# Re-division of PSUM banks between the pair products and the turn buffer, with the second MLP layer, `h2_sb` and weight staging moved to match

A Trainium2 kernel in raw Bass, reviewed for correctness before it was run.

## The reference

~~~python
import numpy as np
import jax
import jax.numpy as jnp
def _softmax(x, axis=-1):
    return jax.nn.softmax(x, axis=axis)
def _gelu(x):
    return jax.nn.gelu(x, approximate=True)
def _silu(x):
    return jax.nn.silu(x)
def _sigmoid(x):
    return jax.nn.sigmoid(x)
def _layernorm(x, axis=-1, eps=1e-05):
    m = jnp.mean(x, axis=axis, keepdims=True)
    v = jnp.var(x, axis=axis, keepdims=True)
    return (x - m) / jnp.sqrt(v + eps)
def _scatter_add(tgt, idx, src, axis=0):
    return tgt.at[idx].add(src)
def _segment_sum(src, seg, n):
    return jax.ops.segment_sum(src, seg, n)
kernel_name = 'mk_dlrm_tower_d1_rec_r8_250044'
def setup_inputs(seed: int=0):
    np.random.seed(seed)
    _w = jnp.asarray
    def _rec_inputs():
        import jax
        import jax.numpy as jnp
        _tk = jax.random.key(seed)
        dense_ctx = jax.random.normal(jax.random.fold_in(_tk, 190), (2048, 16), jnp.float32)
        ids = jnp.stack([jax.random.randint(jax.random.fold_in(_tk, 200 + f), (2048,), 0, v, jnp.int32) for f, v in enumerate([1250, 1250, 12500, 12500, 1000, 1250, 1000, 125000, 125000, 1250, 12500, 1000, 125000, 1250, 125000, 12500, 125000, 1000, 1250, 12500, 1000, 1250, 1250, 1000, 1250, 1250, 12500, 1000, 125000, 12500, 12500, 1000, 1250, 1000, 1250, 1000, 12500, 1000, 1250, 12500])], axis=1)
        tbl_0 = 0.05 * jax.random.normal(jax.random.fold_in(_tk, 500 + 0), (1250, 32), jnp.float32)
        tbl_1 = 0.05 * jax.random.normal(jax.random.fold_in(_tk, 500 + 1), (1250, 32), jnp.float32)
        tbl_2 = 0.05 * jax.random.normal(jax.random.fold_in(_tk, 500 + 2), (12500, 32), jnp.float32)
        tbl_3 = 0.05 * jax.random.normal(jax.random.fold_in(_tk, 500 + 3), (12500, 32), jnp.float32)
        tbl_4 = 0.05 * jax.random.normal(jax.random.fold_in(_tk, 500 + 4), (1000, 32), jnp.float32)
        tbl_5 = 0.05 * jax.random.normal(jax.random.fold_in(_tk, 500 + 5), (1250, 32), jnp.float32)
        tbl_6 = 0.05 * jax.random.normal(jax.random.fold_in(_tk, 500 + 6), (1000, 32), jnp.float32)
        tbl_7 = 0.05 * jax.random.normal(jax.random.fold_in(_tk, 500 + 7), (125000, 32), jnp.float32)
        tbl_8 = 0.05 * jax.random.normal(jax.random.fold_in(_tk, 500 + 8), (125000, 32), jnp.float32)
        tbl_9 = 0.05 * jax.random.normal(jax.random.fold_in(_tk, 500 + 9), (1250, 32), jnp.float32)
        tbl_10 = 0.05 * jax.random.normal(jax.random.fold_in(_tk, 500 + 10), (12500, 32), jnp.float32)
        tbl_11 = 0.05 * jax.random.normal(jax.random.fold_in(_tk, 500 + 11), (1000, 32), jnp.float32)
        tbl_12 = 0.05 * jax.random.normal(jax.random.fold_in(_tk, 500 + 12), (125000, 32), jnp.float32)
        tbl_13 = 0.05 * jax.random.normal(jax.random.fold_in(_tk, 500 + 13), (1250, 32), jnp.float32)
        tbl_14 = 0.05 * jax.random.normal(jax.random.fold_in(_tk, 500 + 14), (125000, 32), jnp.float32)
        tbl_15 = 0.05 * jax.random.normal(jax.random.fold_in(_tk, 500 + 15), (12500, 32), jnp.float32)
        tbl_16 = 0.05 * jax.random.normal(jax.random.fold_in(_tk, 500 + 16), (125000, 32), jnp.float32)
        tbl_17 = 0.05 * jax.random.normal(jax.random.fold_in(_tk, 500 + 17), (1000, 32), jnp.float32)
        tbl_18 = 0.05 * jax.random.normal(jax.random.fold_in(_tk, 500 + 18), (1250, 32), jnp.float32)
        tbl_19 = 0.05 * jax.random.normal(jax.random.fold_in(_tk, 500 + 19), (12500, 32), jnp.float32)
        tbl_20 = 0.05 * jax.random.normal(jax.random.fold_in(_tk, 500 + 20), (1000, 32), jnp.float32)
        tbl_21 = 0.05 * jax.random.normal(jax.random.fold_in(_tk, 500 + 21), (1250, 32), jnp.float32)
        tbl_22 = 0.05 * jax.random.normal(jax.random.fold_in(_tk, 500 + 22), (1250, 32), jnp.float32)
        tbl_23 = 0.05 * jax.random.normal(jax.random.fold_in(_tk, 500 + 23), (1000, 32), jnp.float32)
        tbl_24 = 0.05 * jax.random.normal(jax.random.fold_in(_tk, 500 + 24), (1250, 32), jnp.float32)
        tbl_25 = 0.05 * jax.random.normal(jax.random.fold_in(_tk, 500 + 25), (1250, 32), jnp.float32)
        tbl_26 = 0.05 * jax.random.normal(jax.random.fold_in(_tk, 500 + 26), (12500, 32), jnp.float32)
        tbl_27 = 0.05 * jax.random.normal(jax.random.fold_in(_tk, 500 + 27), (1000, 32), jnp.float32)
        tbl_28 = 0.05 * jax.random.normal(jax.random.fold_in(_tk, 500 + 28), (125000, 32), jnp.float32)
        tbl_29 = 0.05 * jax.random.normal(jax.random.fold_in(_tk, 500 + 29), (12500, 32), jnp.float32)
        tbl_30 = 0.05 * jax.random.normal(jax.random.fold_in(_tk, 500 + 30), (12500, 32), jnp.float32)
        tbl_31 = 0.05 * jax.random.normal(jax.random.fold_in(_tk, 500 + 31), (1000, 32), jnp.float32)
        tbl_32 = 0.05 * jax.random.normal(jax.random.fold_in(_tk, 500 + 32), (1250, 32), jnp.float32)
        tbl_33 = 0.05 * jax.random.normal(jax.random.fold_in(_tk, 500 + 33), (1000, 32), jnp.float32)
        tbl_34 = 0.05 * jax.random.normal(jax.random.fold_in(_tk, 500 + 34), (1250, 32), jnp.float32)
        tbl_35 = 0.05 * jax.random.normal(jax.random.fold_in(_tk, 500 + 35), (1000, 32), jnp.float32)
        tbl_36 = 0.05 * jax.random.normal(jax.random.fold_in(_tk, 500 + 36), (12500, 32), jnp.float32)
        tbl_37 = 0.05 * jax.random.normal(jax.random.fold_in(_tk, 500 + 37), (1000, 32), jnp.float32)
        tbl_38 = 0.05 * jax.random.normal(jax.random.fold_in(_tk, 500 + 38), (1250, 32), jnp.float32)
        tbl_39 = 0.05 * jax.random.normal(jax.random.fold_in(_tk, 500 + 39), (12500, 32), jnp.float32)
        _rk = jax.random.fold_in(_tk, 7)
        W_top1 = 0.0354441 * jax.random.normal(jax.random.fold_in(_tk, 801), (796, 512), jnp.float32)
        W_top2 = 0.0441942 * jax.random.normal(jax.random.fold_in(_tk, 802), (512, 256), jnp.float32)
        W_top3 = 0.0625 * jax.random.normal(jax.random.fold_in(_tk, 803), (256, 1), jnp.float32)
        b_top1 = jnp.zeros((512,), jnp.float32)
        b_top2 = jnp.zeros((256,), jnp.float32)
        return (dense_ctx, ids, tbl_0, tbl_1, tbl_2, tbl_3, tbl_4, tbl_5, tbl_6, tbl_7, tbl_8, tbl_9, tbl_10, tbl_11, tbl_12, tbl_13, tbl_14, tbl_15, tbl_16, tbl_17, tbl_18, tbl_19, tbl_20, tbl_21, tbl_22, tbl_23, tbl_24, tbl_25, tbl_26, tbl_27, tbl_28, tbl_29, tbl_30, tbl_31, tbl_32, tbl_33, tbl_34, tbl_35, tbl_36, tbl_37, tbl_38, tbl_39, W_top1, b_top1, W_top2, b_top2, W_top3)
    dense_ctx, ids, tbl_0, tbl_1, tbl_2, tbl_3, tbl_4, tbl_5, tbl_6, tbl_7, tbl_8, tbl_9, tbl_10, tbl_11, tbl_12, tbl_13, tbl_14, tbl_15, tbl_16, tbl_17, tbl_18, tbl_19, tbl_20, tbl_21, tbl_22, tbl_23, tbl_24, tbl_25, tbl_26, tbl_27, tbl_28, tbl_29, tbl_30, tbl_31, tbl_32, tbl_33, tbl_34, tbl_35, tbl_36, tbl_37, tbl_38, tbl_39, W_top1, b_top1, W_top2, b_top2, W_top3 = _rec_inputs()
    def _L0_rec_setup():
        import jax, jax.numpy as jnp
        import numpy as np
        NUM_FIELDS = 40
        _I_IDX, _J_IDX = np.triu_indices(NUM_FIELDS, k=1)
        key = jax.random.key(seed)
        k1, k2 = jax.random.split(key)
        batch, num_fields, embed_dim = (1024, NUM_FIELDS, 32)
        num_interactions = num_fields * (num_fields - 1) // 2
        embeddings = jax.random.normal(k1, (batch, num_fields, embed_dim), dtype=jnp.float32)
        W = jax.random.normal(k2, (num_interactions, embed_dim, embed_dim), dtype=jnp.float32)
        return {'embeddings': embeddings, 'W': W}
    _L0_rec_all = _L0_rec_setup()
    _L0_rec_in = {k: v for k, v in _L0_rec_all.items() if k in ('W',)}
    del _L0_rec_all
    return {'dense_ctx': dense_ctx, 'ids': ids, 'tbl_0': tbl_0, 'tbl_1': tbl_1, 'tbl_2': tbl_2, 'tbl_3': tbl_3, 'tbl_4': tbl_4, 'tbl_5': tbl_5, 'tbl_6': tbl_6, 'tbl_7': tbl_7, 'tbl_8': tbl_8, 'tbl_9': tbl_9, 'tbl_10': tbl_10, 'tbl_11': tbl_11, 'tbl_12': tbl_12, 'tbl_13': tbl_13, 'tbl_14': tbl_14, 'tbl_15': tbl_15, 'tbl_16': tbl_16, 'tbl_17': tbl_17, 'tbl_18': tbl_18, 'tbl_19': tbl_19, 'tbl_20': tbl_20, 'tbl_21': tbl_21, 'tbl_22': tbl_22, 'tbl_23': tbl_23, 'tbl_24': tbl_24, 'tbl_25': tbl_25, 'tbl_26': tbl_26, 'tbl_27': tbl_27, 'tbl_28': tbl_28, 'tbl_29': tbl_29, 'tbl_30': tbl_30, 'tbl_31': tbl_31, 'tbl_32': tbl_32, 'tbl_33': tbl_33, 'tbl_34': tbl_34, 'tbl_35': tbl_35, 'tbl_36': tbl_36, 'tbl_37': tbl_37, 'tbl_38': tbl_38, 'tbl_39': tbl_39, 'W_top1': W_top1, 'b_top1': b_top1, 'W_top2': W_top2, 'b_top2': b_top2, 'W_top3': W_top3, 'L0_rec_W': _L0_rec_in['W']}
def reference(dense_ctx, ids, tbl_0, tbl_1, tbl_2, tbl_3, tbl_4, tbl_5, tbl_6, tbl_7, tbl_8, tbl_9, tbl_10, tbl_11, tbl_12, tbl_13, tbl_14, tbl_15, tbl_16, tbl_17, tbl_18, tbl_19, tbl_20, tbl_21, tbl_22, tbl_23, tbl_24, tbl_25, tbl_26, tbl_27, tbl_28, tbl_29, tbl_30, tbl_31, tbl_32, tbl_33, tbl_34, tbl_35, tbl_36, tbl_37, tbl_38, tbl_39, W_top1, b_top1, W_top2, b_top2, W_top3, L0_rec_W):
    import jax
    import jax.numpy as jnp
    def _L0_rec_ref(embeddings, W):
        import jax, jax.numpy as jnp
        import numpy as np
        NUM_FIELDS = 40
        _I_IDX, _J_IDX = np.triu_indices(NUM_FIELDS, k=1)
        vi = embeddings[:, _I_IDX, :]
        vj = embeddings[:, _J_IDX, :]
        return jnp.einsum('bke,kef,bkf->bk', vi, W, vj)
    e = jnp.stack([tbl_0[ids[:, 0]], tbl_1[ids[:, 1]], tbl_2[ids[:, 2]], tbl_3[ids[:, 3]], tbl_4[ids[:, 4]], tbl_5[ids[:, 5]], tbl_6[ids[:, 6]], tbl_7[ids[:, 7]], tbl_8[ids[:, 8]], tbl_9[ids[:, 9]], tbl_10[ids[:, 10]], tbl_11[ids[:, 11]], tbl_12[ids[:, 12]], tbl_13[ids[:, 13]], tbl_14[ids[:, 14]], tbl_15[ids[:, 15]], tbl_16[ids[:, 16]], tbl_17[ids[:, 17]], tbl_18[ids[:, 18]], tbl_19[ids[:, 19]], tbl_20[ids[:, 20]], tbl_21[ids[:, 21]], tbl_22[ids[:, 22]], tbl_23[ids[:, 23]], tbl_24[ids[:, 24]], tbl_25[ids[:, 25]], tbl_26[ids[:, 26]], tbl_27[ids[:, 27]], tbl_28[ids[:, 28]], tbl_29[ids[:, 29]], tbl_30[ids[:, 30]], tbl_31[ids[:, 31]], tbl_32[ids[:, 32]], tbl_33[ids[:, 33]], tbl_34[ids[:, 34]], tbl_35[ids[:, 35]], tbl_36[ids[:, 36]], tbl_37[ids[:, 37]], tbl_38[ids[:, 38]], tbl_39[ids[:, 39]]], axis=1)
    z = _L0_rec_ref(e, L0_rec_W)
    z = z.reshape(z.shape[0], -1)
    h = jnp.concatenate([z, dense_ctx], axis=1)
    h = jnp.maximum(h @ W_top1 + b_top1, 0.0)
    h = jnp.maximum(h @ W_top2 + b_top2, 0.0)
    y = h @ W_top3
    return y
_drawn_inputs = setup_inputs
def setup_inputs(seed=0):
    import zlib
    import numpy as np
    out = dict(_drawn_inputs(seed))
    spreads = {'b_top1': (0.0, 0.1), 'b_top2': (0.0, 0.1)}
    factors = {}
    for name, (base, spread) in spreads.items():
        noise = np.random.default_rng([zlib.crc32(name.encode()), seed]).standard_normal(out[name].shape)
        drawn = base * np.exp(spread * noise) if base else spread * noise
        out[name] = jnp.asarray(drawn.astype(out[name].dtype))
    for name, factor in factors.items():
        out[name] = (out[name] * factor).astype(out[name].dtype)
    return out
~~~

## The kernel before

This version passed the check below.

~~~python
from contextlib import ExitStack
import concourse.bass as bass
from concourse import mybir
F32 = mybir.dt.float32
F32R = mybir.dt.float32r
I32 = mybir.dt.int32
U32 = mybir.dt.uint32
ALU = mybir.AluOpType
ACT = mybir.ActivationFunctionType
P = 128
BATCH, FIELDS, E, DENSE = 2048, 40, 32, 16
H1, H2 = 512, 256
B = 512
GROUPS = BATCH // B
ROW_TILES = B // P
FPC = P // E
CHUNKS = FIELDS // FPC
def first_field(c, c_i):
    return 1 if c_i == c else 0
UNITS = [(c, jj, c_i) for c in range(CHUNKS) for c_i in range(c + 1) for jj in range(first_field(c, c_i), FPC)]
N_UNITS = len(UNITS)
PAIRS = []
for _c in range(CHUNKS):
    for _ci in range(_c + 1):
        _n = UNITS.index((_c, first_field(_c, _ci), _ci))
        _left = FPC - first_field(_c, _ci)
        while _left:
            PAIRS.append((_n, min(2, _left)))
            _n, _left = _n + PAIRS[-1][1], _left - PAIRS[-1][1]
N_PAIRS = len(PAIRS)
SLOTS = 3
PAIRS_UP = -(-N_PAIRS // SLOTS) * SLOTS
Z_UNITS = P // FPC
TILE_PAIRS = [[]]
for _p, (_n, _count) in enumerate(PAIRS):
    if sum(PAIRS[q][1] for q in TILE_PAIRS[-1]) + _count > Z_UNITS:
        TILE_PAIRS.append([])
    TILE_PAIRS[-1].append(_p)
Z_TILES = len(TILE_PAIRS)
Z_LAST = Z_TILES - 1
TILE_STARTS = [tile[0] for tile in TILE_PAIRS]
TILE_ENDS = [tile[-1] for tile in TILE_PAIRS]
def z_place(n):
    t = sum(PAIRS[p][0] <= n for p in TILE_STARTS) - 1
    quads = 3 if t == Z_LAST else 4
    pos, quad = divmod(n - PAIRS[TILE_STARTS[t]][0], quads)
    assert pos < E // FPC
    return t, quad, pos
GATHER_SLOTS = 5
TURN_IDS = GATHER_SLOTS * FPC * ROW_TILES
FILLS = FPC + 1
GROUP_FILLS = CHUNKS * FILLS + 1
W_COLS = N_UNITS * P
W_PIECES = 10
PIECE = W_COLS // W_PIECES
STAGES = 3
def group_steps():
    steps = [("split", 0)] + [("fill", 0, f) for f in range(FILLS)]
    pair, waiting = 0, []
    for c in range(CHUNKS):
        for c_i in range(c + 1):
            if c + 1 < CHUNKS and c_i == max(0, c - FILLS):
                steps.append(("split", c + 1))
            mine = [pair, pair + 1]
            pair += 2
            steps += [("multiply", p) for p in mine]
            steps += [("add", p) for p in waiting]
            waiting = mine
            if c + 1 < CHUNKS:
                steps += [("fill", c + 1, f) for f in range(FILLS) if c_i == max(0, c - FILLS + 1 + f)]
    steps += [("add", p) for p in waiting]
    return steps
STEPS = group_steps()
def dlrm_kernel(nc, tables, ids, dense_t, w_int, w1, b1, w2, b2, w3, out):
    with ExitStack() as ctx:
        def sb(name, shape, dt=F32):
            return ctx.enter_context(nc.sbuf_tensor(name, shape, dt))
        def psum(name, shape):
            return ctx.enter_context(nc.psum_tensor(name, shape, F32))
        def sem(name):
            return ctx.enter_context(nc.semaphore(name))
        w_parts = sb("w_parts", [P, W_COLS], F32R)
        ej_parts = sb("ej_parts", [P, 2, FPC, B], F32R)
        e_t = sb("e_t", [P, CHUNKS, B])
        prod = sb("prod", [P, SLOTS, 2, B])
        z_t = sb("z_t", [P, Z_TILES, B])
        w1_sb = sb("w1_sb", [P, Z_TILES, H1])
        w2_sb = sb("w2_sb", [P, H1 // P, H2])
        w3_sb = sb("w3_sb", [P, H2 // P])
        b1_sb = sb("b1_sb", [P, H1 // P])
        b2_sb = sb("b2_sb", [P, H2 // P])
        rows = sb("rows", [P, GATHER_SLOTS, ROW_TILES * FPC, E])
        parts = sb("parts", [P, ROW_TILES * FPC, 2, 2, E], F32R)
        ids_all = sb("ids_all", [P, GROUPS * ROW_TILES * FIELDS], I32)
        ids_now = sb("ids_now", [P, ROW_TILES * FIELDS], I32)
        eye = sb("eye", [P, P])
        eye_r = sb("eye_r", [P, P], F32R)
        ones = sb("ones", [P, 2 * E - FPC])
        y_sb = sb("y_sb", [P, GROUPS * ROW_TILES])
        prod_flat = prod[:].rearrange("p s u b -> p (s u b)")
        h1_sb = prod_flat[:, 0:H1 // P * B].rearrange("p (m b) -> p m b", b=B)
        h2_sb = prod_flat[:, H1 // P * B:(H1 + H2) // P * B].rearrange("p (m b) -> p m b", b=B)
        y_rows = prod_flat[0:GROUPS * ROW_TILES, 0:P]
        stages = [prod_flat[:, 0:PIECE], z_t[:].rearrange("p t b -> p (t b)")[:, 0:PIECE],
                  e_t[:].rearrange("p c b -> p (c b)")[:, 0:PIECE]]
        u_ps = psum("u_ps", [P, 2 * SLOTS, B])
        z_ps = psum("z_ps", [P, B])
        turn_ps = psum("turn_ps", [P, B])
        s_ids = sem("s_ids")
        s_ids_now = sem("s_ids_now")
        s_blank = sem("s_blank")
        s_const = sem("s_const")
        s_ones_blank = sem("s_ones_blank")
        s_ones = sem("s_ones")
        s_eye_r = sem("s_eye_r")
        s_stage = [sem(f"s_stage{i}") for i in range(STAGES)]
        s_w_high = sem("s_w_high")
        s_w_split = sem("s_w_split")
        s_mlp_w = sem("s_mlp_w")
        s_z_blank = sem("s_z_blank")
        s_dense = sem("s_dense")
        s_rows = [sem(f"s_rows{i}") for i in range(GATHER_SLOTS)]
        s_slot_open = sem("s_slot_open")
        s_high = sem("s_high")
        s_low = sem("s_low")
        s_filled = sem("s_filled")
        s_drained = sem("s_drained")
        s_u = sem("s_u")
        s_prod = sem("s_prod")
        s_added = sem("s_added")
        s_z_out = sem("s_z_out")
        s_h1 = sem("s_h1")
        s_h1_relu = sem("s_h1_relu")
        s_h2 = sem("s_h2")
        s_h2_relu = sem("s_h2_relu")
        s_y_turned = sem("s_y_turned")
        s_y_rows = sem("s_y_rows")
        s_out = sem("s_out")
        N_M1, N_M2 = H1 // P, H2 // P
        block = ctx.enter_context(nc.Block())
        @block.sync
        def _(sp):
            sp.dma_start(ids_all[:], ids).then_inc(s_ids, 16)
            for q in range(W_PIECES):
                if q >= STAGES:
                    sp.wait_ge(s_w_split, q - STAGES + 1)
                for r in range(P // E):
                    sp.dma_start(stages[q % STAGES][E * r:E * r + E, :],
                                 w_int[:, PIECE * q:PIECE * (q + 1)]).then_inc(s_stage[q % STAGES], 16)
            sp.dma_start(w1_sb[:], w1).then_inc(s_mlp_w, 16)
            sp.dma_start(w2_sb[:], w2).then_inc(s_mlp_w, 16)
            sp.dma_start(w3_sb[:], w3).then_inc(s_mlp_w, 16)
            sp.dma_start(b1_sb[:], b1).then_inc(s_mlp_w, 16)
            sp.dma_start(b2_sb[:], b2).then_inc(s_mlp_w, 16)
            sp.wait_ge(s_z_blank, 1)
            dense_rows = z_t[3 * E:3 * E + DENSE, Z_LAST, :]
            sp.dma_start(dense_rows, dense_t[:, 0:B]).then_inc(s_dense, 16)
            with sp.Fori(1, GROUPS) as g:
                sp.wait_ge(s_h1, g * N_M1)
                sp.dma_start(dense_rows, dense_t[:, bass.ds(g * B, B)]).then_inc(s_dense, 16)
            sp.wait_ge(s_y_rows, 1)
            sp.dma_start(out, y_rows).then_inc(s_out, 16)
            sp.wait_ge(s_out, 16)
        @block.gpsimd
        def _(pool):
            pool.memset(eye[:], 0.0).then_inc(s_blank, 1)
            pool.wait_ge(s_blank, 1)
            pool.affine_select(out=eye[:], in_=eye[:], compare_op=ALU.not_equal, fill=1.0, base=0,
                               pattern=[[-1, P]], channel_multiplier=1).then_inc(s_const, 1)
            pool.wait_ge(s_ids, 16)
            with pool.Fori(0, GROUPS) as g:
                for c in range(CHUNKS):
                    turn, slot = divmod(c, GATHER_SLOTS)
                    if slot == 0:
                        pool.tensor_copy(ids_now[:, turn * TURN_IDS:(turn + 1) * TURN_IDS],
                                         ids_all[:, bass.ds(g * (ROW_TILES * FIELDS) + turn * TURN_IDS, TURN_IDS)]
                                         ).then_inc(s_ids_now, 1)
                        pool.wait_ge(s_ids_now, g * (CHUNKS // GATHER_SLOTS) + (turn + 1))
                    if c >= GATHER_SLOTS:
                        pool.wait_ge(s_filled, g * GROUP_FILLS + (GROUP_FILLS + (c - GATHER_SLOTS + 1) * FILLS))
                    else:
                        pool.wait_ge(s_filled, g * GROUP_FILLS + (c + CHUNKS - GATHER_SLOTS + 1) * FILLS)
                    pool.sem_inc(s_slot_open, 1)
                    for f in range(FPC):
                        for t in range(ROW_TILES):
                            at = (FPC * c + f) * ROW_TILES + t
                            pool.indirect_dma_start(
                                out=rows[:, slot, t * FPC + f, :], out_offset=None, in_=tables[FPC * c + f],
                                in_offset=bass.IndirectOffsetOnAxis(ap=ids_now[:, at:at + 1].bitcast(U32), axis=0),
                            ).then_inc(s_rows[slot], 16)
        @block.scalar
        def _(act):
            act.sem_inc(s_drained, 1)
            act.sem_inc(s_z_out, 1)
            act.wait_ge(s_const, 1)
            act.copy(eye_r[:], eye[:]).then_inc(s_eye_r, 1)
            for q in range(W_PIECES):
                act.wait_ge(s_stage[q % STAGES], 16 * (P // E) * (q // STAGES + 1))
                act.copy(w_parts[:, PIECE * q:PIECE * (q + 1)], stages[q % STAGES]).then_inc(s_w_high, 1)
            act.wait_ge(s_mlp_w, 5 * 16)
            with act.Fori(0, GROUPS) as g:
                for step in STEPS:
                    if step[0] == "split":
                        _, c = step
                        turn, slot = divmod(c, GATHER_SLOTS)
                        act.wait_ge(s_rows[slot], g * (16 * ROW_TILES * FPC * (CHUNKS // GATHER_SLOTS))
                                    + 16 * ROW_TILES * FPC * (turn + 1))
                        twice = rows[:, slot].unsqueeze(2).to_broadcast([P, ROW_TILES * FPC, 2, E])
                        act.copy(parts[:, :, :, 0, :], twice).then_inc(s_high, 1)
                    if step[0] == "fill":
                        _, c, f = step
                        act.wait_ge(s_filled, g * GROUP_FILLS + (GROUP_FILLS + c * FILLS + f + 1))
                        dst = ej_parts[:, c % 2, f, :] if f < FPC else e_t[:, c, :]
                        act.copy(dst, turn_ps[:]).then_inc(s_drained, 1)
                    if step[0] == "add":
                        p = step[1]
                        if p in TILE_ENDS:
                            t = TILE_ENDS.index(p)
                            top = 3 * E if t == Z_LAST else P
                            act.wait_ge(s_added, g * PAIRS_UP + (SLOTS + p + 1))
                            act.copy(z_t[0:top, t, :], z_ps[0:top, :]).then_inc(s_z_out, 1)
                for m in range(N_M1):
                    act.wait_ge(s_h1, g * N_M1 + (m + 1))
                    act.activation(h1_sb[:, m, :], u_ps[:, m, :], ACT.Relu, bias=b1_sb[:, m:m + 1]
                                   ).then_inc(s_h1_relu, 1)
                for m in range(N_M2):
                    act.wait_ge(s_h2, g * N_M2 + (m + 1))
                    act.activation(h2_sb[:, m, :], u_ps[:, N_M1 + m, :], ACT.Relu, bias=b2_sb[:, m:m + 1]
                                   ).then_inc(s_h2_relu, 1)
                act.wait_ge(s_filled, g * GROUP_FILLS + 2 * GROUP_FILLS)
                act.copy(y_sb[:, bass.ds(g * ROW_TILES, ROW_TILES)], turn_ps[:, 0:ROW_TILES]).then_inc(s_drained, 1)
            act.wait_ge(s_y_turned, 1)
            act.copy(y_rows, turn_ps[0:GROUPS * ROW_TILES, 0:P]).then_inc(s_y_rows, 1)
        @block.vector
        def _(dve):
            dve.sem_inc(s_prod, SLOTS)
            dve.memset(ones[:], 0.0).then_inc(s_ones_blank, 1)
            dve.wait_ge(s_ones_blank, 1)
            for m in range(FPC):
                dve.memset(ones[E * m:E * m + E, E - FPC + m:E - FPC + m + 1], 1.0).then_inc(s_ones, 1)
            dve.memset(z_t[3 * E:P, Z_LAST, :], 0.0).then_inc(s_z_blank, 1)
            half = slice(P // 2, P)
            for q in range(W_PIECES):
                dve.wait_ge(s_w_high, q + 1)
                w_q = w_parts[half, PIECE * q:PIECE * (q + 1)]
                dve.tensor_tensor(w_q, stages[q % STAGES][half, :], w_q.bitcast(F32), ALU.subtract
                                  ).then_inc(s_w_split, 1)
            with dve.Fori(0, GROUPS) as g:
                for step in STEPS:
                    if step[0] == "split":
                        _, c = step
                        slot = c % GATHER_SLOTS
                        dve.wait_ge(s_high, g * CHUNKS + (c + 1))
                        twice = rows[:, slot].unsqueeze(2).to_broadcast([P, ROW_TILES * FPC, 2, E])
                        dve.tensor_tensor(parts[:, :, :, 1, :], twice, parts[:, :, :, 0, :].bitcast(F32),
                                          ALU.subtract).then_inc(s_low, 1)
                    if step[0] == "multiply":
                        p = step[1]
                        first, count = PAIRS[p]
                        c, jj, c_i = UNITS[first]
                        slot = p % SLOTS
                        dve.wait_ge(s_u, g * N_PAIRS + (p + 1))
                        dve.wait_ge(s_added, g * PAIRS_UP + (p + 1))
                        if c_i == c:
                            dve.wait_ge(s_drained, g * GROUP_FILLS + (1 + (c + 1) * FILLS))
                        e_i = e_t[:, c_i:c_i + 1, :].to_broadcast([P, count, B])
                        dve.tensor_tensor(prod[:, slot, 0:count, :], u_ps[:, 2 * slot:2 * slot + count, :], e_i,
                                          ALU.mult).then_inc(s_prod, 1 if p < N_PAIRS - 1 else 1 + PAIRS_UP - N_PAIRS)
        @block.tensor
        def _(pe):
            pe.sem_inc(s_added, SLOTS)
            pe.sem_inc(s_filled, GROUP_FILLS)
            four_parts = parts[:].rearrange("p n a b e -> p n (a b e)")
            whole_rows = rows[:].rearrange("p s (t f) e -> p s t (f e)", f=FPC)
            pe.wait_ge(s_eye_r, 1)
            pe.wait_ge(s_ones, FPC)
            pe.wait_ge(s_w_split, W_PIECES)
            pe.wait_ge(s_mlp_w, 5 * 16)
            with pe.Fori(0, GROUPS) as g:
                for step in STEPS:
                    if step[0] == "fill":
                        _, c, f = step
                        if f == 0:
                            pe.wait_ge(s_low, g * CHUNKS + (c + 1))
                        pe.wait_ge(s_drained, g * GROUP_FILLS + (c * FILLS + f + 1))
                        for t in range(ROW_TILES):
                            cols = turn_ps[:, t * P:(t + 1) * P]
                            if f < FPC:
                                mm = pe.matmul(cols, four_parts[:, t * FPC + f, :], eye_r[:], start=True, stop=True)
                            else:
                                mm = pe.transpose(cols, whole_rows[:, c % GATHER_SLOTS, t, :], eye[:])
                        mm.then_inc(s_filled, 1)
                    if step[0] == "multiply":
                        p = step[1]
                        first, count = PAIRS[p]
                        slot = p % SLOTS
                        pe.wait_ge(s_prod, g * PAIRS_UP + (p + 1))
                        for u in range(count):
                            c, jj, c_i = UNITS[first + u]
                            if c_i == 0:
                                pe.wait_ge(s_drained, g * GROUP_FILLS + (1 + c * FILLS + jj + 1))
                            w = w_parts[:, P * (first + u):P * (first + u + 1)]
                            mm = pe.matmul(u_ps[:, 2 * slot + u, :], w, ej_parts[:, c % 2, jj, :],
                                           start=True, stop=True)
                        mm.then_inc(s_u, 1)
                    if step[0] == "add":
                        p = step[1]
                        first, count = PAIRS[p]
                        slot = p % SLOTS
                        pe.wait_ge(s_prod, g * PAIRS_UP + (SLOTS + p + 1))
                        for u in range(count):
                            n = first + u
                            t, quad, pos = z_place(n)
                            if u == 0 and p in TILE_STARTS:
                                pe.wait_ge(s_z_out, g * Z_TILES + (t + 1))
                            last_of_quad = not any(z_place(k)[:2] == (t, quad) for k in range(n + 1, N_UNITS))
                            mm = pe.matmul(z_ps[E * quad:E * quad + E, :],
                                           ones[:, E - FPC - FPC * pos:2 * E - FPC - FPC * pos],
                                           prod[:, slot, u, :], start=(pos == 0), stop=last_of_quad)
                        mm.then_inc(s_added, 1 if p < N_PAIRS - 1 else 1 + PAIRS_UP - N_PAIRS)
                pe.wait_ge(s_prod, g * PAIRS_UP + (SLOTS + PAIRS_UP))
                for m in range(N_M1):
                    for t in range(Z_LAST):
                        pe.matmul(u_ps[:, m, :], w1_sb[:, t, m * P:(m + 1) * P], z_t[:, t, :],
                                  start=(t == 0), stop=False)
                pe.wait_ge(s_z_out, g * Z_TILES + (Z_TILES + 1))
                pe.wait_ge(s_dense, g * 16 + 16)
                for m in range(N_M1):
                    pe.matmul(u_ps[:, m, :], w1_sb[:, Z_LAST, m * P:(m + 1) * P], z_t[:, Z_LAST, :],
                              start=False, stop=True).then_inc(s_h1, 1)
                for k in range(N_M1):
                    pe.wait_ge(s_h1_relu, g * N_M1 + (k + 1))
                    for m in range(N_M2):
                        mm = pe.matmul(u_ps[:, N_M1 + m, :], w2_sb[:, k, m * P:(m + 1) * P], h1_sb[:, k, :],
                                       start=(k == 0), stop=(k == N_M1 - 1))
                        if k == N_M1 - 1:
                            mm.then_inc(s_h2, 1)
                pe.wait_ge(s_h2_relu, g * N_M2 + N_M2)
                pe.wait_ge(s_drained, g * GROUP_FILLS + GROUP_FILLS)
                for t in range(ROW_TILES):
                    for k in range(N_M2):
                        mm = pe.matmul(turn_ps[:, t:t + 1], h2_sb[:, k, t * P:(t + 1) * P], w3_sb[:, k:k + 1],
                                       start=(k == 0), stop=(k == N_M2 - 1))
                mm.then_inc(s_filled, 1)
            pe.wait_ge(s_drained, GROUPS * GROUP_FILLS + 1)
            pe.matmul(turn_ps[0:GROUPS * ROW_TILES, 0:P], y_sb[:], eye[:], start=True, stop=True
                      ).then_inc(s_y_turned, 1)
def pair_index(i, j):
    return i * FIELDS - i * (i + 1) // 2 + j - i - 1
def unit_pairs():
    none = FIELDS * (FIELDS - 1) // 2
    return [[pair_index(FPC * c_i + s, FPC * c + jj) if FPC * c_i + s < FPC * c + jj else none
             for s in range(FPC)] for c, jj, c_i in UNITS]
def z_row_sources():
    pairs = FIELDS * (FIELDS - 1) // 2
    none = pairs + DENSE
    source = [[none] * Z_TILES for _ in range(P)]
    for n, four in enumerate(unit_pairs()):
        t, quad, pos = z_place(n)
        for s, k in enumerate(four):
            source[E * quad + FPC * pos + s][t] = k if k < pairs else none
    for d in range(DENSE):
        source[3 * E + d][Z_LAST] = pairs + d
    return source
def kernel(**inputs):
    import numpy as np
    import concourse.bacc as bacc
    from concourse.bass_utils import run_bass_kernel_spmd
    x = {k: np.asarray(v) for k, v in inputs.items()}
    w = np.concatenate([x["L0_rec_W"], np.zeros((1, E, E), np.float32)])
    w = w[np.array(unit_pairs()).reshape(-1)].transpose(2, 0, 1).reshape(E, W_COLS)
    w1 = np.concatenate([x["W_top1"], np.zeros((1, H1), np.float32)])[np.array(z_row_sources())]
    arrays = {
        "ids": x["ids"].reshape(GROUPS, ROW_TILES, P, FIELDS).transpose(2, 0, 3, 1).reshape(P, -1),
        "dense_t": x["dense_ctx"].T,
        "w_int": w,
        "w1": w1,
        "b1": x["b_top1"].reshape(H1 // P, P).T,
        "w2": x["W_top2"].reshape(H1 // P, P, H2).transpose(1, 0, 2),
        "b2": x["b_top2"].reshape(H2 // P, P).T,
        "w3": x["W_top3"].reshape(H2 // P, P).T,
    }
    for f in range(FIELDS):
        arrays[f"tbl_{f}"] = x[f"tbl_{f}"]
    arrays = {k: np.ascontiguousarray(v) for k, v in arrays.items()}
    nc = bacc.Bacc("TRN2", target_bir_lowering=False, num_devices=1)
    ap = {k: nc.dram_tensor(k, a.shape, mybir.dt.from_np(a.dtype), kind="ExternalInput").ap()
          for k, a in arrays.items()}
    y = nc.dram_tensor("y", (GROUPS * ROW_TILES, P), F32, kind="ExternalOutput").ap()
    dlrm_kernel(nc, [ap[f"tbl_{f}"] for f in range(FIELDS)], ap["ids"], ap["dense_t"], ap["w_int"],
                ap["w1"], ap["b1"], ap["w2"], ap["b2"], ap["w3"], y)
    r = run_bass_kernel_spmd(nc, [arrays], core_ids=[0])
    return r.results[0]["y"].reshape(BATCH, 1)
~~~

## The change

The change gives the turn buffer two PSUM banks, so that TensorE can fill one while ScalarE drains the other. It pays for them by cutting the pair product ring from three slots to two. The second MLP layer accumulates in the two turn banks as numbered fills of the same ring, and its output gets a buffer of its own because `prod` now holds only h1. Weight staging uses fourteen smaller pieces in four stages, since `prod` shrinks and `e_t` has room for two stages.

~~~diff
--- before.py
+++ after.py
@@ -27,9 +27,9 @@
         while _left:
             PAIRS.append((_n, min(2, _left)))
             _n, _left = _n + PAIRS[-1][1], _left - PAIRS[-1][1]
 N_PAIRS = len(PAIRS)
-SLOTS = 3
+SLOTS = 2
 PAIRS_UP = -(-N_PAIRS // SLOTS) * SLOTS
 Z_UNITS = P // FPC
 TILE_PAIRS = [[]]
 for _p, (_n, _count) in enumerate(PAIRS):
@@ -48,13 +48,16 @@
     return t, quad, pos
 GATHER_SLOTS = 5
 TURN_IDS = GATHER_SLOTS * FPC * ROW_TILES
 FILLS = FPC + 1
-GROUP_FILLS = CHUNKS * FILLS + 1
+TURN_BANKS = 2
+MLP_FILLS = CHUNKS * FILLS
+Y_FILL = MLP_FILLS + H2 // P
+GROUP_FILLS = -(-(Y_FILL + 1) // TURN_BANKS) * TURN_BANKS
 W_COLS = N_UNITS * P
-W_PIECES = 10
+W_PIECES = 14
 PIECE = W_COLS // W_PIECES
-STAGES = 3
+STAGES = 4
 def group_steps():
     steps = [("split", 0)] + [("fill", 0, f) for f in range(FILLS)]
     pair, waiting = 0, []
     for c in range(CHUNKS):
@@ -88,8 +91,9 @@
         w2_sb = sb("w2_sb", [P, H1 // P, H2])
         w3_sb = sb("w3_sb", [P, H2 // P])
         b1_sb = sb("b1_sb", [P, H1 // P])
         b2_sb = sb("b2_sb", [P, H2 // P])
+        h2_sb = sb("h2_sb", [P, H2 // P, B])
         rows = sb("rows", [P, GATHER_SLOTS, ROW_TILES * FPC, E])
         parts = sb("parts", [P, ROW_TILES * FPC, 2, 2, E], F32R)
         ids_all = sb("ids_all", [P, GROUPS * ROW_TILES * FIELDS], I32)
         ids_now = sb("ids_now", [P, ROW_TILES * FIELDS], I32)
@@ -98,15 +102,15 @@
         ones = sb("ones", [P, 2 * E - FPC])
         y_sb = sb("y_sb", [P, GROUPS * ROW_TILES])
         prod_flat = prod[:].rearrange("p s u b -> p (s u b)")
         h1_sb = prod_flat[:, 0:H1 // P * B].rearrange("p (m b) -> p m b", b=B)
-        h2_sb = prod_flat[:, H1 // P * B:(H1 + H2) // P * B].rearrange("p (m b) -> p m b", b=B)
         y_rows = prod_flat[0:GROUPS * ROW_TILES, 0:P]
+        e_t_flat = e_t[:].rearrange("p c b -> p (c b)")
         stages = [prod_flat[:, 0:PIECE], z_t[:].rearrange("p t b -> p (t b)")[:, 0:PIECE],
-                  e_t[:].rearrange("p c b -> p (c b)")[:, 0:PIECE]]
+                  e_t_flat[:, 0:PIECE], e_t_flat[:, PIECE:2 * PIECE]]
         u_ps = psum("u_ps", [P, 2 * SLOTS, B])
         z_ps = psum("z_ps", [P, B])
-        turn_ps = psum("turn_ps", [P, B])
+        turn_ps = psum("turn_ps", [P, TURN_BANKS, B])
         s_ids = sem("s_ids")
         s_ids_now = sem("s_ids_now")
         s_blank = sem("s_blank")
         s_const = sem("s_const")
@@ -130,14 +134,13 @@
         s_added = sem("s_added")
         s_z_out = sem("s_z_out")
         s_h1 = sem("s_h1")
         s_h1_relu = sem("s_h1_relu")
-        s_h2 = sem("s_h2")
-        s_h2_relu = sem("s_h2_relu")
         s_y_turned = sem("s_y_turned")
         s_y_rows = sem("s_y_rows")
         s_out = sem("s_out")
         N_M1, N_M2 = H1 // P, H2 // P
+        assert N_M1 == 2 * SLOTS and N_M2 == TURN_BANKS
         block = ctx.enter_context(nc.Block())
         @block.sync
         def _(sp):
             sp.dma_start(ids_all[:], ids).then_inc(s_ids, 16)
@@ -189,9 +192,9 @@
                                 in_offset=bass.IndirectOffsetOnAxis(ap=ids_now[:, at:at + 1].bitcast(U32), axis=0),
                             ).then_inc(s_rows[slot], 16)
         @block.scalar
         def _(act):
-            act.sem_inc(s_drained, 1)
+            act.sem_inc(s_drained, TURN_BANKS)
             act.sem_inc(s_z_out, 1)
             act.wait_ge(s_const, 1)
             act.copy(eye_r[:], eye[:]).then_inc(s_eye_r, 1)
             for q in range(W_PIECES):
@@ -210,9 +213,9 @@
                     if step[0] == "fill":
                         _, c, f = step
                         act.wait_ge(s_filled, g * GROUP_FILLS + (GROUP_FILLS + c * FILLS + f + 1))
                         dst = ej_parts[:, c % 2, f, :] if f < FPC else e_t[:, c, :]
-                        act.copy(dst, turn_ps[:]).then_inc(s_drained, 1)
+                        act.copy(dst, turn_ps[:, (c * FILLS + f) % TURN_BANKS, :]).then_inc(s_drained, 1)
                     if step[0] == "add":
                         p = step[1]
                         if p in TILE_ENDS:
                             t = TILE_ENDS.index(p)
@@ -223,15 +226,16 @@
                     act.wait_ge(s_h1, g * N_M1 + (m + 1))
                     act.activation(h1_sb[:, m, :], u_ps[:, m, :], ACT.Relu, bias=b1_sb[:, m:m + 1]
                                    ).then_inc(s_h1_relu, 1)
                 for m in range(N_M2):
-                    act.wait_ge(s_h2, g * N_M2 + (m + 1))
-                    act.activation(h2_sb[:, m, :], u_ps[:, N_M1 + m, :], ACT.Relu, bias=b2_sb[:, m:m + 1]
-                                   ).then_inc(s_h2_relu, 1)
+                    act.wait_ge(s_filled, g * GROUP_FILLS + (GROUP_FILLS + MLP_FILLS + m + 1))
+                    act.activation(h2_sb[:, m, :], turn_ps[:, (MLP_FILLS + m) % TURN_BANKS, :], ACT.Relu,
+                                   bias=b2_sb[:, m:m + 1]).then_inc(s_drained, 1)
                 act.wait_ge(s_filled, g * GROUP_FILLS + 2 * GROUP_FILLS)
-                act.copy(y_sb[:, bass.ds(g * ROW_TILES, ROW_TILES)], turn_ps[:, 0:ROW_TILES]).then_inc(s_drained, 1)
+                act.copy(y_sb[:, bass.ds(g * ROW_TILES, ROW_TILES)], turn_ps[:, Y_FILL % TURN_BANKS, 0:ROW_TILES]
+                         ).then_inc(s_drained, GROUP_FILLS - Y_FILL)
             act.wait_ge(s_y_turned, 1)
-            act.copy(y_rows, turn_ps[0:GROUPS * ROW_TILES, 0:P]).then_inc(s_y_rows, 1)
+            act.copy(y_rows, turn_ps[0:GROUPS * ROW_TILES, 0, 0:P]).then_inc(s_y_rows, 1)
         @block.vector
         def _(dve):
             dve.sem_inc(s_prod, SLOTS)
             dve.memset(ones[:], 0.0).then_inc(s_ones_blank, 1)
@@ -261,9 +265,9 @@
                         slot = p % SLOTS
                         dve.wait_ge(s_u, g * N_PAIRS + (p + 1))
                         dve.wait_ge(s_added, g * PAIRS_UP + (p + 1))
                         if c_i == c:
-                            dve.wait_ge(s_drained, g * GROUP_FILLS + (1 + (c + 1) * FILLS))
+                            dve.wait_ge(s_drained, g * GROUP_FILLS + (TURN_BANKS + (c + 1) * FILLS))
                         e_i = e_t[:, c_i:c_i + 1, :].to_broadcast([P, count, B])
                         dve.tensor_tensor(prod[:, slot, 0:count, :], u_ps[:, 2 * slot:2 * slot + count, :], e_i,
                                           ALU.mult).then_inc(s_prod, 1 if p < N_PAIRS - 1 else 1 + PAIRS_UP - N_PAIRS)
         @block.tensor
@@ -283,9 +287,9 @@
                         if f == 0:
                             pe.wait_ge(s_low, g * CHUNKS + (c + 1))
                         pe.wait_ge(s_drained, g * GROUP_FILLS + (c * FILLS + f + 1))
                         for t in range(ROW_TILES):
-                            cols = turn_ps[:, t * P:(t + 1) * P]
+                            cols = turn_ps[:, (c * FILLS + f) % TURN_BANKS, t * P:(t + 1) * P]
                             if f < FPC:
                                 mm = pe.matmul(cols, four_parts[:, t * FPC + f, :], eye_r[:], start=True, stop=True)
                             else:
                                 mm = pe.transpose(cols, whole_rows[:, c % GATHER_SLOTS, t, :], eye[:])
@@ -297,9 +301,9 @@
                         pe.wait_ge(s_prod, g * PAIRS_UP + (p + 1))
                         for u in range(count):
                             c, jj, c_i = UNITS[first + u]
                             if c_i == 0:
-                                pe.wait_ge(s_drained, g * GROUP_FILLS + (1 + c * FILLS + jj + 1))
+                                pe.wait_ge(s_drained, g * GROUP_FILLS + (TURN_BANKS + c * FILLS + jj + 1))
                             w = w_parts[:, P * (first + u):P * (first + u + 1)]
                             mm = pe.matmul(u_ps[:, 2 * slot + u, :], w, ej_parts[:, c % 2, jj, :],
                                            start=True, stop=True)
                         mm.then_inc(s_u, 1)
@@ -327,24 +331,24 @@
                 pe.wait_ge(s_dense, g * 16 + 16)
                 for m in range(N_M1):
                     pe.matmul(u_ps[:, m, :], w1_sb[:, Z_LAST, m * P:(m + 1) * P], z_t[:, Z_LAST, :],
                               start=False, stop=True).then_inc(s_h1, 1)
+                pe.wait_ge(s_drained, g * GROUP_FILLS + (MLP_FILLS + N_M2))
                 for k in range(N_M1):
                     pe.wait_ge(s_h1_relu, g * N_M1 + (k + 1))
                     for m in range(N_M2):
-                        mm = pe.matmul(u_ps[:, N_M1 + m, :], w2_sb[:, k, m * P:(m + 1) * P], h1_sb[:, k, :],
-                                       start=(k == 0), stop=(k == N_M1 - 1))
+                        mm = pe.matmul(turn_ps[:, (MLP_FILLS + m) % TURN_BANKS, :], w2_sb[:, k, m * P:(m + 1) * P],
+                                       h1_sb[:, k, :], start=(k == 0), stop=(k == N_M1 - 1))
                         if k == N_M1 - 1:
-                            mm.then_inc(s_h2, 1)
-                pe.wait_ge(s_h2_relu, g * N_M2 + N_M2)
-                pe.wait_ge(s_drained, g * GROUP_FILLS + GROUP_FILLS)
+                            mm.then_inc(s_filled, 1)
+                pe.wait_ge(s_drained, g * GROUP_FILLS + (TURN_BANKS + MLP_FILLS + N_M2))
                 for t in range(ROW_TILES):
                     for k in range(N_M2):
-                        mm = pe.matmul(turn_ps[:, t:t + 1], h2_sb[:, k, t * P:(t + 1) * P], w3_sb[:, k:k + 1],
-                                       start=(k == 0), stop=(k == N_M2 - 1))
-                mm.then_inc(s_filled, 1)
-            pe.wait_ge(s_drained, GROUPS * GROUP_FILLS + 1)
-            pe.matmul(turn_ps[0:GROUPS * ROW_TILES, 0:P], y_sb[:], eye[:], start=True, stop=True
+                        mm = pe.matmul(turn_ps[:, Y_FILL % TURN_BANKS, t:t + 1], h2_sb[:, k, t * P:(t + 1) * P],
+                                       w3_sb[:, k:k + 1], start=(k == 0), stop=(k == N_M2 - 1))
+                mm.then_inc(s_filled, GROUP_FILLS - Y_FILL)
+            pe.wait_ge(s_drained, GROUPS * GROUP_FILLS + TURN_BANKS)
+            pe.matmul(turn_ps[0:GROUPS * ROW_TILES, 0, 0:P], y_sb[:], eye[:], start=True, stop=True
                       ).then_inc(s_y_turned, 1)
 def pair_index(i, j):
     return i * FIELDS - i * (i + 1) // 2 + j - i - 1
 def unit_pairs():
~~~

## The check

The check is the build for the chip, then a run in the instruction-level simulator with its race detector on. The run must end, and the outputs must be finite and agree with the reference within bounds. The ways it can end:

A. it passes
B. a data race: two accesses to the same memory (SBUF, PSUM or DRAM) that nothing orders, a PSUM bank conflict among them
C. a semaphore race: a wait that different increments can meet, or an increment or clear that is not ordered with a wait and can change what the wait sees
D. deadlock or hang: instructions wait on each other for ever, whether the build finds the cycle, the simulator stops, or the run times out
E. NaN or inf turns up in an output or on the way
F. wrong values: finite, but they differ from the reference by more than the check allows
G. a read of memory that was never written or still holds another tile's data, or an access out of bounds
H. the build refuses the kernel: no space, an operand or instruction that the hardware rules do not allow, or a check of the builder such as low-precision accumulation
I. the chip stops the program with an error

## The review, before the run

**Sizes.**
- There are 210 units and 110 pairs, so `PAIRS_UP` = 110 and the padding increment becomes 0.
- `W_COLS` = 26880 = 14 × 1920.
- The stages fit: `prod` has 2048 columns and `z_t` 3584. `e_t` has 5120 against the 3840 that two stages take.
- The blanked `z_t[3 * E:P, Z_LAST, :]` starts at column 3072, clear of the stage.
- SBUF total is unchanged: `prod` loses 4096 bytes per partition and `h2_sb` takes 4096.
- PSUM needs 4 + 1 + 2 = 7 banks, and each matmul output stays inside one bank.

**Turn ring counts (the place that deserves the least trust).**
- `MLP_FILLS` = 50, `Y_FILL` = 52, `GROUP_FILLS` = 54.
- `s_filled` starts at 54 and gains 50 + 2 + 2 = 54 per group. `s_drained` starts at 2 and also gains 54. Because 54 is even, bank parity holds across groups.
- Fill i waits for `s_drained` ≥ 54g + i + 1, which means i − 1 drains. The last of those is fill i − 2, the previous user of that bank.
- In a later group, fill 0 needs 54g + 1. Two MLP drains leave exactly 54g and the y copy jumps it to 54g + 2, so fill 0 waits for y, which used bank 0.
- Layer 2 waits for 54g + 52, so all fifty fills are drained before both banks are overwritten. Its two interleaved accumulations are in different banks, so neither start flag clears the other.
- The y matmuls wait for 54g + 54, so both Relu reads are done. The ScalarE y copy waits for 54g + 108, which only the last y matmul's +2 reaches.
- The closing wait is 218 = 4·54 + 2, the final total.

**Readers of `s_drained` and `s_filled`.**
- The offset 1 became `TURN_BANKS` both in the DVE wait for `e_t` and in the PE wait for `ej_parts`.
- For c < 5 the gather wait is 54g + 5(c + 6). The initial 54 meets it in group 0 (at most 50). Later it demands the fills of chunk c + 5 in the previous group.

**Two product slots.**
- PE multiply p needs product p − 2. DVE product p needs add p − 2.
- PE order is multiply 2k, multiply 2k+1, add 2k−2, add 2k−1. Multiply 2k needs product 2k−2, hence add 2k−4, which PE issued in the preceding block. Multiply 2k+1 needs add 2k−3 likewise. No cycle.
- At the tail, product 108 needs add 106, which follows multiply 109, and that needs only product 107. This also closes.
- 110 is even, so slots line up between groups.

**`u_ps` and `prod` reuse.**
- Layer 1 overwrites all four `u_ps` banks after `pe.wait_ge(s_prod, g * PAIRS_UP + (SLOTS + PAIRS_UP))`, when every DVE read is over.
- The next group's multiplies follow the PE waits on all four `s_h1_relu`, so ScalarE has left those banks.
- h1 fills all of `prod`. ScalarE writes it after `s_h1`, which follows every add on PE.
- DVE next writes `prod` after an `s_u` from PE, behind the layer 2 reads.
- `y_rows` is written after `s_y_turned`, which is later still.

**`h2_sb`.** ScalarE rewrites it only after the next group's layer 2 matmuls, which follow the y matmuls in PE program order.

**Bank conflicts.** ScalarE reads one turn bank while PE writes the other. DVE reads one slot's two banks while PE writes the other slot's two.

**Staging.**
- The SP engine waits `q - STAGES + 1` on `s_w_split`, so the previous user of that stage is split. DVE waits for `s_w_high`, so ScalarE's read is over too.
- ScalarE waits for the full 64 per piece on each stage's own semaphore.
- PE waits for all 14 splits, so later writes into `prod`, `z_t` and `e_t` come after.

**`parts` and `ej_parts`.** ScalarE still waits for every fill of chunk c before the split of c + 1. Fills into an `ej_parts` half follow its last multiplies on PE.

**Numerics and reads.** The same products and dtypes are used. Every turn column read was written by that fill. Increments of 2 on one instruction already occurred before at the padded pair.

Chances: A 93%, B 2%, C 1%, D 1%, E 0.5%, F 1%, G 0.5%, H 0.5%, I 0.5%.

Forecast: A.

## The result

The version passed the check.

## Which parts matter

Each of these was run through the same check:

- the change without its part at lines 134 to 193 (from `s_h2 = sem("s_h2")`) of the kernel before: deadlocked ("DeadlockException: Deadlock detected! / simulate(): machine quiescent with 15 timeline(s) still parked — deadlock: /   core 0 I-1000: parked on SemWait { wait: SyncWait { sync_type: semaphore, id: 128, ant_name: Some("s_added"), wait_mode: sem_ge_reg, wait_value: None, wait_reg: Some("Activation_tmp_997") }, receive_overhead_ns: 8 }")

## Why

The version passed, and one run with a part left out fixes how one of its numbers matters. The rest below is counted from the code.

**The starting credit of the turn ring.** The part left out spans `s_h2 = sem("s_h2")` to `act.sem_inc(s_drained, ...)`. It removes two semaphores that nothing uses any more, adds an assert, and raises the credit from 1 to `TURN_BANKS`. Only the credit acts at run time.

With credit 1, `s_drained` stands at N + 1 after N drains. The waits written as `TURN_BANKS + ...` then ask for one drain more than they should. Early chunks survive: for PE's `ej_parts` wait the next fill of the same chunk supplies the extra drain, and for DVE's `e_t` wait the next chunk's first fill does.

Chunk 9 has no next chunk. In the first group, after all fifty fills, the count is 51, and DVE's diagonal wait asks for 2 + 50 = 52. In code order:
- DVE stops at product 108, before its increment of `s_prod`.
- PE has issued multiplies 108 and 109 and adds 106 and 107. It stops at add 108, which needs `s_prod` 111.
- ScalarE is at the copy of the last z tile, which waits for `s_added` 112. Its next `s_drained` increment, the h2 Relu, stands after that wait in its program.

So ScalarE waits for PE, PE for DVE, and DVE for ScalarE. The tool line shows ScalarE (`Activation_tmp_997`) parked on `s_added`. The two other waiters come from the count, not from the printed line.

**Bank reuse in the ring.** With credit 2, fill i passes `pe.wait_ge(s_drained, g * GROUP_FILLS + (c * FILLS + f + 1))` after i − 1 drains, so fill i − 2, the earlier user of its bank, has been read. Layer 2 opens both banks at once and therefore waits for `MLP_FILLS + N_M2` = 52, which is all fifty drains.

**Even group length.** A group has 53 real fills. Rounding `GROUP_FILLS` to 54 keeps parity, and the y matmul and y copy each add `GROUP_FILLS - Y_FILL` = 2. Before the y copy the count is 54(g + 1), and the next group's first fill needs one more, so it waits for that copy.

With 53, the two Relu drains alone would satisfy that wait while y still sits in bank 0. Then only the path through `s_low`, which follows ScalarE's next split, would stand between them (not run).

**Two product slots.** Product p needs add p − 2 and multiply p needs product p − 2. PE issues adds one block behind the multiplies, and add p − 2 stands behind no multiply that needs product p or a later one, so no cycle forms. There are 110 pairs, so the padding is zero and slots line up between groups.

**Memory that changed hands.** h1 fills all 2048 columns of `prod`. ScalarE writes it only after `s_h1`, behind PE's wait for every product and behind all adds. h2 can no longer share that space. ScalarE rewrites `h2_sb` only after its own wait on `s_filled` for the previous y, so the old reads are over.

**Staging.** A piece of 1920 columns fits every stage, and 2 × 1920 fits in `e_t`. The old piece of 2688 would overrun the 2048 columns of `prod` (not run).

**Not settled.** No other part was left out alone, so the rounding, the layer 2 wait and the staging rest on counting. No timing is shown, so whether two turn banks gain anything is open.

## On a chip

No chip run is shown. The design has ScalarE read one turn bank while TensorE writes the other, and the Trainium skill's page "PSUM — Partial Sum Buffer" reports that accesses to different banks run clean on trn2, while two engines overlapping in one bank and quadrant end in status 1004 and mostly wrong reads. That the semaphores keep the engines in different banks rests on the code and the simulator pass alone.

## The review in hindsight

The forecast was right. The deciding step was counting the ring: "`s_drained` starts at 2 and also gains 54", followed by checking that "The offset 1 became `TURN_BANKS` both in the DVE wait for `e_t` and in the PE wait for `ej_parts`". The run with credit 1 fails where that credit and those offsets stop agreeing, so the section marked as deserving the least trust, with the list of readers after it, was the right one.

One argument could be tighter. For `h2_sb` the review relied on PE program order between the y matmuls and the next layer 2. ScalarE's own `act.wait_ge(s_filled, g * GROUP_FILLS + 2 * GROUP_FILLS)` orders the rewrite directly. The conclusion stands either way.

## What to carry to other kernels

When a ring of buffers changes depth, list every wait on its semaphores and check that the starting credit changed together with the offset of each wait that counts finished drains; the wait of a fill for a free buffer keeps its offset, as it does here. Count the last trip separately: here, with a credit one too small, later fills supplied the missing count until no fill was left, and by the count the kernel stopped near the end of the first group instead of at the start. When banks are chosen by an index inside a loop trip, check that the number of increments per trip is a multiple of the ring's depth.
